# Filler matmuls between the transposes in the routing tail of the GIN phase, with a width parameter on `keep_busy`

A Trainium2 kernel in raw Bass, reviewed for correctness before it was run.

## The reference

~~~python
import numpy as np
import jax
import jax.numpy as jnp
def _softmax(x, axis=-1):
    return jax.nn.softmax(x, axis=axis)
def _gelu(x):
    return jax.nn.gelu(x, approximate=True)
def _silu(x):
    return jax.nn.silu(x)
def _sigmoid(x):
    return jax.nn.sigmoid(x)
def _layernorm(x, axis=-1, eps=1e-05):
    m = jnp.mean(x, axis=axis, keepdims=True)
    v = jnp.var(x, axis=axis, keepdims=True)
    return (x - m) / jnp.sqrt(v + eps)
def _scatter_add(tgt, idx, src, axis=0):
    return tgt.at[idx].add(src)
def _segment_sum(src, seg, n):
    return jax.ops.segment_sum(src, seg, n)
kernel_name = 'mk_gnn_ffn_d2_gnn_r32_20dd61'
def setup_inputs(seed: int=0):
    np.random.seed(seed)
    _w = jnp.asarray
    def _rec_inputs():
        import jax
        import jax.numpy as jnp
        _gk = jax.random.key(seed)
        x = -0.0002117 + 1 * jax.random.normal(jax.random.fold_in(_gk, 1), (3125, 256), jnp.float32)
        _s = jax.random.randint(jax.random.fold_in(_gk, 2), (25000,), 0, 3125, jnp.int32)
        _d = jax.random.randint(jax.random.fold_in(_gk, 3), (25000,), 0, 3125, jnp.int32)
        _loop = jnp.arange(3125, dtype=jnp.int32)
        src = jnp.concatenate([_s, _d, _loop])
        dst = jnp.concatenate([_d, _s, _loop])
        _o = jnp.argsort(dst, stable=True)
        src = src[_o]
        dst = dst[_o]
        edge_attr_4 = 0.00117183 + 1.0004 * jax.random.normal(jax.random.fold_in(_gk, 12), (53125, 4), jnp.float32)
        edge_attr_8 = -0.000615933 + 0.999959 * jax.random.normal(jax.random.fold_in(_gk, 13), (53125, 8), jnp.float32)
        node_vec1 = jax.random.uniform(jax.random.fold_in(_gk, 14), (3125, 1), jnp.float32, 0.0, 1)
        return (x, src, dst, edge_attr_4, edge_attr_8, node_vec1)
    x, src, dst, edge_attr_4, edge_attr_8, node_vec1 = _rec_inputs()
    def _L0_gnn_setup():
        import jax, jax.numpy as jnp
        import numpy as np
        N = 3125
        E = 50000
        D = 256
        BN_EPS = 1e-05
        key = jax.random.key(seed)
        ks = jax.random.split(key, 6)
        node_feats = jax.random.normal(ks[0], (N, D), dtype=jnp.float32)
        src = jax.random.randint(ks[1], (E,), 0, N, dtype=jnp.int64)
        dst = jax.random.randint(ks[2], (E,), 0, N, dtype=jnp.int64)
        eps = jnp.zeros((1,), dtype=jnp.float32)
        W1 = jax.random.normal(ks[3], (D, 2 * D), dtype=jnp.float32) * (1.0 / np.sqrt(D))
        b1 = jnp.zeros((2 * D,), dtype=jnp.float32)
        W2 = jax.random.normal(ks[4], (2 * D, D), dtype=jnp.float32) * (1.0 / np.sqrt(2 * D))
        b2 = jnp.zeros((D,), dtype=jnp.float32)
        gamma = jnp.ones((D,), dtype=jnp.float32)
        beta = jnp.zeros((D,), dtype=jnp.float32)
        return {'node_feats': node_feats, 'src': src, 'dst': dst, 'eps': eps, 'W1': W1, 'b1': b1, 'W2': W2, 'b2': b2, 'gamma': gamma, 'beta': beta}
    _L0_gnn_all = _L0_gnn_setup()
    _L0_gnn_in = {k: v for k, v in _L0_gnn_all.items() if k in ('eps', 'W1', 'b1', 'W2', 'b2', 'gamma', 'beta')}
    del _L0_gnn_all
    def _L0_ffn_setup():
        import jax, jax.numpy as jnp
        import numpy as np
        B, S, H, F, E, K = (8, 128, 256, 512, 16, 2)
        EPS = 1e-05
        key = jax.random.key(seed)
        ks = jax.random.split(key, 9)
        sc = 0.02
        return {'x': jax.random.normal(ks[0], (B, S, H), dtype=jnp.float32), 'gate_w': jax.random.normal(ks[1], (H, E), dtype=jnp.float32) * sc, 'gate_b': jnp.zeros((E,), dtype=jnp.float32), 'w1': jax.random.normal(ks[2], (E, H, F), dtype=jnp.float32) * sc, 'b1': jnp.zeros((E, F), dtype=jnp.float32), 'w2': jax.random.normal(ks[3], (E, F, H), dtype=jnp.float32) * sc, 'b2': jnp.zeros((E, H), dtype=jnp.float32), 'gamma': jnp.ones((H,), dtype=jnp.float32), 'beta': jnp.zeros((H,), dtype=jnp.float32)}
    _L0_ffn_all = _L0_ffn_setup()
    _L0_ffn_in = {k: v for k, v in _L0_ffn_all.items() if k in ('gate_w', 'gate_b', 'w1', 'b1', 'w2', 'b2', 'gamma', 'beta')}
    del _L0_ffn_all
    def _L1_gnn_setup():
        import jax, jax.numpy as jnp
        import numpy as np
        import math
        N = 30000
        E = 18750
        MUL = 64
        NES = 8
        FCN = 64
        NUM_NEIGHBORS = 20.0
        SILU_NORM = 1.679
        INV_SQRT3 = 1.0 / math.sqrt(3.0)
        def _split(x):
            return (x[:, :MUL], x[:, MUL:].reshape(-1, MUL, 3))
        key = jax.random.key(seed)
        ks = jax.random.split(key, 16)
        inp = {'node_input': jax.random.normal(ks[0], (N, 4 * MUL), jnp.float32), 'node_attr': jnp.ones((N, 1), jnp.float32), 'edge_src': jax.random.randint(ks[1], (E,), 0, N), 'edge_dst': jax.random.randint(ks[2], (E,), 0, N), 'edge_attr': jax.random.normal(ks[3], (E, 4), jnp.float32), 'edge_scalars': jax.random.normal(ks[4], (E, NES), jnp.float32), 'sc_w0': jax.random.normal(ks[5], (MUL, MUL), jnp.float32), 'sc_w1': jax.random.normal(ks[6], (MUL, MUL), jnp.float32), 'lin1_w0': jax.random.normal(ks[7], (MUL, MUL), jnp.float32), 'lin1_w1': jax.random.normal(ks[8], (MUL, MUL), jnp.float32), 'fc_w1': jax.random.normal(ks[9], (NES, FCN), jnp.float32), 'fc_w2': jax.random.normal(ks[10], (FCN, 4 * MUL), jnp.float32), 'lin2_w00': jax.random.normal(ks[11], (MUL, MUL), jnp.float32), 'lin2_w01': jax.random.normal(ks[12], (MUL, MUL), jnp.float32), 'lin2_w10': jax.random.normal(ks[13], (MUL, MUL), jnp.float32), 'lin2_w11': jax.random.normal(ks[14], (MUL, MUL), jnp.float32)}
        return inp
    _L1_gnn_all = _L1_gnn_setup()
    _L1_gnn_in = {k: v for k, v in _L1_gnn_all.items() if k in ('sc_w0', 'sc_w1', 'lin1_w0', 'lin1_w1', 'fc_w1', 'fc_w2', 'lin2_w00', 'lin2_w01', 'lin2_w10', 'lin2_w11')}
    del _L1_gnn_all
    def _L1_ffn_setup():
        import jax, jax.numpy as jnp
        import numpy as np
        C = 256
        HID = 1024
        E = 8
        TEMP = 1.0
        key = jax.random.key(seed)
        ks = jax.random.split(key, 7)
        x = jax.random.normal(ks[0], (8, 512, C), dtype=jnp.float32)
        W1 = jax.random.normal(ks[1], (C, HID), dtype=jnp.float32) * 0.02
        b1 = jnp.zeros((HID,), dtype=jnp.float32)
        Wg = jax.random.normal(ks[2], (HID, E), dtype=jnp.float32) * 0.02
        bg = jnp.zeros((E,), dtype=jnp.float32)
        Wd = jax.random.normal(ks[3], (E, HID, C), dtype=jnp.float32) * 0.02
        bd = jnp.zeros((E, C), dtype=jnp.float32)
        return {'x': x, 'W1': W1, 'b1': b1, 'Wg': Wg, 'bg': bg, 'Wd': Wd, 'bd': bd}
    _L1_ffn_all = _L1_ffn_setup()
    _L1_ffn_in = {k: v for k, v in _L1_ffn_all.items() if k in ('W1', 'b1', 'Wg', 'bg', 'Wd', 'bd')}
    del _L1_ffn_all
    return {'x': x, 'src': src, 'dst': dst, 'edge_attr_4': edge_attr_4, 'edge_attr_8': edge_attr_8, 'node_vec1': node_vec1, 'L0_gnn_eps': _L0_gnn_in['eps'], 'L0_gnn_W1': _L0_gnn_in['W1'], 'L0_gnn_b1': _L0_gnn_in['b1'], 'L0_gnn_W2': _L0_gnn_in['W2'], 'L0_gnn_b2': _L0_gnn_in['b2'], 'L0_gnn_gamma': _L0_gnn_in['gamma'], 'L0_gnn_beta': _L0_gnn_in['beta'], 'L0_ffn_gate_w': _L0_ffn_in['gate_w'], 'L0_ffn_gate_b': _L0_ffn_in['gate_b'], 'L0_ffn_w1': _L0_ffn_in['w1'], 'L0_ffn_b1': _L0_ffn_in['b1'], 'L0_ffn_w2': _L0_ffn_in['w2'], 'L0_ffn_b2': _L0_ffn_in['b2'], 'L0_ffn_gamma': _L0_ffn_in['gamma'], 'L0_ffn_beta': _L0_ffn_in['beta'], 'L1_gnn_sc_w0': _L1_gnn_in['sc_w0'], 'L1_gnn_sc_w1': _L1_gnn_in['sc_w1'], 'L1_gnn_lin1_w0': _L1_gnn_in['lin1_w0'], 'L1_gnn_lin1_w1': _L1_gnn_in['lin1_w1'], 'L1_gnn_fc_w1': _L1_gnn_in['fc_w1'], 'L1_gnn_fc_w2': _L1_gnn_in['fc_w2'], 'L1_gnn_lin2_w00': _L1_gnn_in['lin2_w00'], 'L1_gnn_lin2_w01': _L1_gnn_in['lin2_w01'], 'L1_gnn_lin2_w10': _L1_gnn_in['lin2_w10'], 'L1_gnn_lin2_w11': _L1_gnn_in['lin2_w11'], 'L1_ffn_W1': _L1_ffn_in['W1'], 'L1_ffn_b1': _L1_ffn_in['b1'], 'L1_ffn_Wg': _L1_ffn_in['Wg'], 'L1_ffn_bg': _L1_ffn_in['bg'], 'L1_ffn_Wd': _L1_ffn_in['Wd'], 'L1_ffn_bd': _L1_ffn_in['bd']}
def reference(x, src, dst, edge_attr_4, edge_attr_8, node_vec1, L0_gnn_eps, L0_gnn_W1, L0_gnn_b1, L0_gnn_W2, L0_gnn_b2, L0_gnn_gamma, L0_gnn_beta, L0_ffn_gate_w, L0_ffn_gate_b, L0_ffn_w1, L0_ffn_b1, L0_ffn_w2, L0_ffn_b2, L0_ffn_gamma, L0_ffn_beta, L1_gnn_sc_w0, L1_gnn_sc_w1, L1_gnn_lin1_w0, L1_gnn_lin1_w1, L1_gnn_fc_w1, L1_gnn_fc_w2, L1_gnn_lin2_w00, L1_gnn_lin2_w01, L1_gnn_lin2_w10, L1_gnn_lin2_w11, L1_ffn_W1, L1_ffn_b1, L1_ffn_Wg, L1_ffn_bg, L1_ffn_Wd, L1_ffn_bd):
    import jax
    import jax.numpy as jnp
    def _L0_gnn_ref(node_feats, src, dst, eps, W1, b1, W2, b2, gamma, beta):
        import jax, jax.numpy as jnp
        import numpy as np
        N = 3125
        E = 50000
        D = 256
        BN_EPS = 1e-05
        n = node_feats.shape[0]
        neigh = jax.ops.segment_sum(node_feats[src], dst, num_segments=n)
        h = (1.0 + eps) * node_feats + neigh
        h = jax.nn.relu(h @ W1 + b1) @ W2 + b2
        mean = jnp.mean(h, axis=0)
        var = jnp.mean(jnp.square(h - mean), axis=0)
        h = (h - mean) * jax.lax.rsqrt(var + BN_EPS) * gamma + beta
        return h
    def _L0_ffn_ref(x, gate_w, gate_b, w1, b1, w2, b2, gamma, beta):
        import jax, jax.numpy as jnp
        import numpy as np
        B, S, H, F, E, K = (8, 128, 256, 512, 16, 2)
        EPS = 1e-05
        gate_logits = x @ gate_w + gate_b
        topk_vals, topk_idx = jax.lax.top_k(gate_logits, K)
        topk_w = jax.nn.softmax(topk_vals, axis=-1)
        h = jax.nn.relu(jnp.einsum('bsh,ehf->bsef', x, w1) + b1)
        expert_out = jnp.einsum('bsef,efh->bseh', h, w2) + b2
        sel = jnp.take_along_axis(expert_out, topk_idx[:, :, :, None], axis=2)
        moe = jnp.sum(topk_w[..., None] * sel, axis=2)
        y = x + moe
        mu = jnp.mean(y, axis=-1, keepdims=True)
        var = jnp.var(y, axis=-1, keepdims=True)
        return (y - mu) / jnp.sqrt(var + EPS) * gamma + beta
    def _L1_gnn_ref(node_input, node_attr, edge_src, edge_dst, edge_attr, edge_scalars, sc_w0, sc_w1, lin1_w0, lin1_w1, fc_w1, fc_w2, lin2_w00, lin2_w01, lin2_w10, lin2_w11):
        import jax, jax.numpy as jnp
        import numpy as np
        import math
        N = 30000
        E = 18750
        MUL = 64
        NES = 8
        FCN = 64
        NUM_NEIGHBORS = 20.0
        SILU_NORM = 1.679
        INV_SQRT3 = 1.0 / math.sqrt(3.0)
        def _split(x):
            return (x[:, :MUL], x[:, MUL:].reshape(-1, MUL, 3))
        n = node_input.shape[0]
        inv_mul = 1.0 / math.sqrt(MUL)
        x0, x1 = _split(node_input)
        a = node_attr
        s0 = x0 @ sc_w0 * a * inv_mul
        s1 = jnp.einsum('nuc,uv->nvc', x1, sc_w1) * a[:, :, None] * inv_mul
        y0 = x0 @ lin1_w0 * a * inv_mul
        y1 = jnp.einsum('nuc,uv->nvc', x1, lin1_w1) * a[:, :, None] * inv_mul
        h = jax.nn.silu(edge_scalars @ fc_w1 * (1.0 / math.sqrt(NES))) * SILU_NORM
        w = h @ fc_w2 * (1.0 / math.sqrt(FCN))
        w_a, w_b, w_c, w_d = (w[:, :MUL], w[:, MUL:2 * MUL], w[:, 2 * MUL:3 * MUL], w[:, 3 * MUL:])
        xg0 = y0[edge_src]
        xg1 = y1[edge_src]
        ea0 = edge_attr[:, :1]
        ea1 = edge_attr[:, 1:4]
        mid0 = w_a * xg0 * ea0
        mid1 = w_b * jnp.einsum('euc,ec->eu', xg1, ea1) * INV_SQRT3
        mid2 = (w_c * xg0)[:, :, None] * ea1[:, None, :]
        mid3 = (w_d * ea0)[:, :, None] * xg1
        mids = jnp.concatenate([mid0, mid1, mid2.reshape(-1, 3 * MUL), mid3.reshape(-1, 3 * MUL)], axis=1)
        agg = jax.ops.segment_sum(mids, edge_dst, num_segments=n)
        agg = agg * (1.0 / math.sqrt(NUM_NEIGHBORS))
        z0a = agg[:, :MUL]
        z0b = agg[:, MUL:2 * MUL]
        z1a = agg[:, 2 * MUL:5 * MUL].reshape(n, MUL, 3)
        z1b = agg[:, 5 * MUL:].reshape(n, MUL, 3)
        inv2 = 1.0 / math.sqrt(2 * MUL)
        o0 = (z0a @ lin2_w00 + z0b @ lin2_w01) * a * inv2
        o1 = (jnp.einsum('nuc,uv->nvc', z1a, lin2_w10) + jnp.einsum('nuc,uv->nvc', z1b, lin2_w11)) * a[:, :, None] * inv2
        c_s = math.sin(math.pi / 8.0)
        c_x = math.cos(math.pi / 8.0)
        out0 = c_s * s0 + c_x * o0
        out1 = c_s * s1 + c_x * o1
        return jnp.concatenate([out0, out1.reshape(n, 3 * MUL)], axis=1)
    def _L1_ffn_ref(x, W1, b1, Wg, bg, Wd, bd):
        import jax, jax.numpy as jnp
        import numpy as np
        C = 256
        HID = 1024
        E = 8
        TEMP = 1.0
        orig_shape = x.shape
        xf = x.reshape(-1, orig_shape[-1])
        H = jax.nn.gelu(xf @ W1 + b1, approximate=False)
        probs = jax.nn.softmax((H @ Wg + bg) / TEMP, axis=-1)
        assign = jnp.argmax(probs, axis=-1)
        out = jnp.zeros_like(xf)
        for e in range(Wd.shape[0]):
            y = H @ Wd[e] + bd[e]
            sel = (assign == e)[:, None]
            out = out + jnp.where(sel, probs[:, e:e + 1] * y, 0.0)
        return out.reshape(orig_shape)
    x = x + _L0_gnn_ref(_layernorm(x, axis=-1), src, dst, L0_gnn_eps, L0_gnn_W1, L0_gnn_b1, L0_gnn_W2, L0_gnn_b2, L0_gnn_gamma, L0_gnn_beta)
    x = x + _L0_ffn_ref(_layernorm(x, axis=-1)[None], L0_ffn_gate_w, L0_ffn_gate_b, L0_ffn_w1, L0_ffn_b1, L0_ffn_w2, L0_ffn_b2, L0_ffn_gamma, L0_ffn_beta)[0]
    x = x + _L1_gnn_ref(_layernorm(x, axis=-1), node_vec1, src, dst, edge_attr_4, edge_attr_8, L1_gnn_sc_w0, L1_gnn_sc_w1, L1_gnn_lin1_w0, L1_gnn_lin1_w1, L1_gnn_fc_w1, L1_gnn_fc_w2, L1_gnn_lin2_w00, L1_gnn_lin2_w01, L1_gnn_lin2_w10, L1_gnn_lin2_w11)
    x = x + _L1_ffn_ref(_layernorm(x, axis=-1)[None], L1_ffn_W1, L1_ffn_b1, L1_ffn_Wg, L1_ffn_bg, L1_ffn_Wd, L1_ffn_bd)[0]
    return x
_drawn_inputs = setup_inputs
def setup_inputs(seed=0):
    import zlib
    import numpy as np
    out = dict(_drawn_inputs(seed))
    spreads = {'L0_gnn_b1': (0.0, 0.526),
     'L0_gnn_b2': (0.0, 0.8),
     'L0_gnn_gamma': (1.0, 0.2),
     'L0_gnn_beta': (0.0, 0.1),
     'L0_ffn_gate_b': (0.0, 0.275),
     'L0_ffn_b1': (0.0, 0.8),
     'L0_ffn_b2': (0.0, 0.1),
     'L0_ffn_gamma': (1.0, 0.2),
     'L0_ffn_beta': (0.0, 0.1),
     'L1_ffn_b1': (0.0, 0.8),
     'L1_ffn_bg': (0.0, 0.8),
     'L1_ffn_bd': (0.0, 0.8)}
    factors = {'L1_ffn_W1': 6.468, 'L1_ffn_Wg': 6.558, 'L1_ffn_Wd': 7.798}
    for name, (base, spread) in spreads.items():
        noise = np.random.default_rng([zlib.crc32(name.encode()), seed]).standard_normal(out[name].shape)
        drawn = base * np.exp(spread * noise) if base else spread * noise
        out[name] = jnp.asarray(drawn.astype(out[name].dtype))
    for name, factor in factors.items():
        out[name] = (out[name] * factor).astype(out[name].dtype)
    return out
~~~

## The kernel before

This version passed the check below.

Parts that the change does not touch are left out, as marked.

~~~python
from contextlib import ExitStack
import math
import concourse.bass as bass
from concourse import mybir
N, D = 3125, 256
E = 53125
P = 125
T = N // P
G = 5
NG = T // G
W = G * P
CUTS = [(0, 313), (313, W)]
SPANS = [(0, 112), (112, P)]
EC = E // P
ER = 25
EG = EC // ER
REC = 16
TAIL = 256
KC = 2
SB = KC * 128
NB = -(-E // SB)
NPAIR = NB + T - 1
HALVES = [(0, 128), (128, NB - 128)]
LANES = 256
WREC = D + 4
TOK = 128
EPS = 1e-5
MAGIC = 12582912.0
VALS = 128 * 6 + 800
OFF = 128 * 6
MUL = 64
INV_MUL = 1.0 / math.sqrt(MUL)
SILU_NORM = 1.679
C_S, C_X = math.sin(math.pi / 8.0), math.cos(math.pi / 8.0)
F32, BF16, I32, U32 = mybir.dt.float32, mybir.dt.bfloat16, mybir.dt.int32, mybir.dt.uint32
ALU, ACT, AX = mybir.AluOpType, mybir.ActivationFunctionType, mybir.AxisListType
ds = bass.ds
GNN_B1, GNN_B2, GNN_GAMMA, GNN_BETA, FFN0_B1, FFN1_B1 = 0, 4, 6, 8, 10, 74
VEC_ROWS = 82
GIN_HID = 512
class Kept:
    pass
HR = 6
class Phase:
# ... lines 45 to 52 left out
        self.spent += self.taken
        if what[0] is None and len(self.spent) > 70:
            self.nc.clear_and_free_semaphores(list(self.spent))
            self.nc.all_engine_barrier()
            self.spent.clear()
    def sb(self, name, shape, dt=F32):
        return self.ctx.enter_context(self.nc.sbuf_tensor(f"{self.name}_{name}", shape, dt))
    def ps(self, name, shape, dt=F32):
        return self.ctx.enter_context(self.nc.psum_tensor(f"{self.name}_ps_{name}", shape, dt))
    def sem(self, name):
        self.taken.append(self.nc.alloc_semaphore(f"{self.name}_{name}"))
        return self.taken[-1]
    def sems(self, name, n):
        return [self.sem(f"{name}{j}") for j in range(n)]
def pass_on(eng, gate):
    eng.sem_inc(gate, 1)
class GroupNorm:
    def __init__(self, ph):
        self.stats, self.mv = ph.sb("ln_stats", [128, G, 6]), ph.sb("ln_mv", [128, G, 2])
        self.std, self.rstd = ph.sb("ln_std", [128, G]), ph.sb("ln_rstd", [128, G])
        self.stats_done, self.mv_done = ph.sem("ln_stats_done"), ph.sem("ln_mv_done")
        self.std_done, self.rstd_done = ph.sem("ln_std_done"), ph.sem("ln_rstd_done")
        self.out_done, self.gate = ph.sem("ln_out_done"), ph.sem("ln_gate")
def group_stats(dve, k, ln, i, first=False):
    for j in range(G):
        dve.bn_stats(ln.stats[0:P, j, :], row(k.x_sb, i * G + j)).then_inc(ln.stats_done, 1)
    dve.wait_ge(ln.stats_done, i * G + G)
    if not first:
        dve.wait_ge(ln.out_done, i * G)
    pass_on(dve, ln.gate)
    for j in range(G):
        dve.bn_aggr(ln.mv[0:P, j, :], ln.stats[0:P, j, :]).then_inc(ln.mv_done, 1)
def group_root(act, k, ln, i):
    act.wait_ge(ln.mv_done, i * G + G)
    act.activation(ln.std[0:P, :], ln.mv[0:P, :, 1], ACT.Sqrt, bias=k.eps5[0:P, 0:1]).then_inc(ln.std_done, 1)
def group_rstd(dve, ln, i):
    dve.wait_ge(ln.std_done, i + 1)
    dve.reciprocal(ln.rstd[0:P, :], ln.std[0:P, :]).then_inc(ln.rstd_done, 1)
    dve.wait_ge(ln.mv_done, i * G + G)
    dve.wait_ge(ln.rstd_done, i + 1)
def group_tile(dve, k, ln, i, j, target):
    dve.tensor_scalar(target, row(k.x_sb, i * G + j), ln.mv[0:P, j, 0:1], ln.rstd[0:P, j:j + 1],
                      ALU.subtract, ALU.mult).then_inc(ln.out_done, 1)
def row(buf, at, lo=0, hi=None, parts=P):
    return buf[0:parts, ds(at, 1), lo:hi].rearrange("p o d -> p (o d)")
def keep_busy(pe, k, to, n):
    for i in range(n):
        pe.matmul(to, k.ident[:, :], k.iota[:, 0:256], start=(i == 0), stop=(i == n - 1))
def prepare(nc, k):
    BG = T * EG
    CW = 17
    chunks = [(c, min(128, BG - c)) for c in range(0, BG, 128)]
    with Phase(nc, "prep") as ph:
        rows, iota_i = ph.sb("rows", [VEC_ROWS, 128]), ph.sb("iota_i", [128, LANES], I32)
        dst_i, src_i = ph.sb("dst_i", [128, EC], I32), ph.sb("src_i", [128, EC], I32)
        ends, ends_tail = ph.sb("ends", [128, EC, 2], I32), ph.sb("ends_tail", [128, 2, 2], I32)
        ea4, ea8, rec = ph.sb("ea4", [128, EC, 4]), ph.sb("ea8", [128, EC, 8]), ph.sb("rec", [128, EC, REC])
        tail = ph.sb("tail", [128, 2 * REC])
        dst_f, fall, falls = ph.sb("dst_f", [128, EC]), ph.sb("fall", [128, EC]), ph.sb("falls", [128, 1])
        unsorted_i = ph.sb("unsorted", [128, 1], I32)
        tile_f, tile_h = ph.sb("tile_f", [128, EC]), ph.sb("tile_h", [128, EC], BF16)
        marks = ph.sb("marks", [128, T * EC], BF16)
        less = marks[:, 0:(T - 1) * EC].rearrange("p (t c) -> p t c", c=EC)
        tile_start, lane = ph.sb("tile_start", [128, T + 1]), ph.sb("lane", [128, 2])
        onehot = marks[:, :].rearrange("p (r t g) -> p r t g", r=ER, t=T)
        cum = ph.sb("cum", [128, ER + 1, BG], BF16)
        base, sel = ph.sb("base", [128, BG]), ph.sb("sel", [128, 2, BG])
        totals, totals_b = ph.sb("totals", [128, len(chunks)]), ph.sb("totals_b", [128, len(chunks), 128])
        pos_f, pos_i = ph.sb("pos_f", [128, EG, ER]), ph.sb("pos_i", [128, EC], I32)
        row_st, idx_st = ph.sb("row_st", [128, G, REC]), ph.sb("idx_st", [128, G], I32)
        ends_st = ph.sb("ends_st", [128, G, 2], I32)
        ends_t = [ph.sb(f"ends_t{h}", [128, 128, KC, 2], I32) for h in range(2)]
        ends_f = [ph.sb(f"ends_f{h}", [128, 128, KC, 2]) for h in range(2)]
        at_b, before_b = ph.sb("at_b", [128, T + 1]), ph.sb("before_b", [128, T + 1])
        pairs_n, some = ph.sb("pairs_n", [128, T]), ph.sb("some", [128, T])
        pair_end, shift, dshift = ph.sb("pair_end", [128, 2, T]), ph.sb("shift", [128, T]), ph.sb("dshift", [128, T])
        cmp, col = ph.sb("cmp", [128, 2, T]), ph.sb("col", [128, 2, 2])
        wide = ph.sb("wide", [128, 2, 2, 128])
        tile_row, block_row = ph.sb("tile_row", [128, 256]), ph.sb("block_row", [128, 256])
        chosen = ph.sb("chosen", [128, 2, NPAIR])
        stats, mv = ph.sb("stats", [128, T, 6]), ph.sb("mv", [128, T, 2])
        std, rstd, x_shift = ph.sb("std", [128, T]), ph.sb("rstd", [128, T]), ph.sb("x_shift", [128, T])
        below = ph.sb("below", [128, VALS])
        ps_small = ph.ps("small", [128, 4])
        ps_count = ph.ps("count", [128, T - 1, CW])
        ps_tot = ph.ps("tot", [128, 128])
        ps_wide = ph.ps("wide", [128, 512])
        ps_block, blocks_ready = ph.ps("block", [128, KC, 256]), ph.sem("blocks_ready")
        ps_two = [ph.ps(f"two{f}", [128, KC, NPAIR]) for f in range(2)]
        dst_in, src_in, ea_in, x_in = ph.sem("dst_in"), ph.sem("src_in"), ph.sems("ea_in", 2), ph.sems("x_in", NG)
        loaded, ident_zero, ident_made, zeroed, consts, dst_made, next_found, tail_made, spare_zero = (
            ph.sem(x) for x in ("loaded", "ident_zero", "ident_made", "zeroed", "consts", "dst_made", "next_found", "tail_made", "spare_zero"))
        step, iota_made, eps_made, lane_sum, falls_made, falls_sum, flag_made, less_made, counted = (
# ... lines 146 to 159 left out
        def _(sp):
# ... lines 161 to 170 left out
            for at, a in ((GNN_B1, k.L0_gnn_b1), (GNN_B2, k.L0_gnn_b2), (GNN_GAMMA, k.L0_gnn_gamma), (GNN_BETA, k.L0_gnn_beta),
                          (FFN0_B1, k.L0_ffn_b1), (FFN1_B1, k.L1_ffn_b1)):
                vec(at, a)
            for to, a in ((k.gate_b, k.L0_ffn_gate_b), (k.bg, k.L1_ffn_bg), (k.gamma, k.L0_ffn_gamma), (k.beta, k.L0_ffn_beta),
                          (k.eps, k.L0_gnn_eps)):
                sp.dma_start(to[:, :], a.partition_broadcast(128)).then_inc(loaded, 16)
            sp.wait_ge(flag_made, 1)
            unsorted = sp.value_load(unsorted_i[0:1, 0:1], min_val=0, max_val=E)
# ... lines 179 to 228 left out
        def _(pool):
            pool.memset(k.ident[:, :], 0.0).then_inc(ident_zero, 1)
            pool.iota(iota_i[:, :], pattern=[[1, LANES]], base=0, channel_multiplier=0).then_inc(consts, 1)
            pool.memset(k.ones[:, :], 1.0).then_inc(consts, 1)
            pool.memset(k.onesf[:, :], 1.0).then_inc(consts, 1)
            pool.wait_ge(ident_zero, 1)
            pool.affine_select(out=k.ident[:, :], in_=k.ident[:, :], compare_op=ALU.not_equal, fill=1.0, base=0,
                               pattern=[[-1, 128]], channel_multiplier=1).then_inc(ident_made, 1)
            pool.memset(below[:, :], 1.0).then_inc(zeroed, 1)
# ... lines 238 to 272 left out
        def _(pe):
            pe.wait_ge(consts, 3)
            pe.wait_ge(iota_made, 1)
            for c in range(2):
                last = pe.matmul(ps_small[:, c:c + 1], k.iota[0:1, c * 128:(c + 1) * 128], k.onesf[0:1, 0:1], start=True, stop=True)
            last.then_inc(lane_sum, 1)
            pe.wait_ge(ident_made, 1)
            pe.wait_ge(dst_made, 1)
            pe.matmul(ps_small[0:P - 1, 3:4], k.ident[0:P, 1:P], dst_f[0:P, 0:1], start=True, stop=True).then_inc(next_found, 1)
            pe.wait_ge(falls_made, 1)
            pe.matmul(ps_small[:, 2:3], k.onesf[0:P, :], falls[0:P, :], start=True, stop=True).then_inc(falls_sum, 1)
# ... lines 284 to 310 left out
            for q in range(2):
                for c in range(2):
                    at = q * 256 + c * 128
                    last = pe.matmul(ps_wide[:, at:at + 128], wide[:, q, c, :], k.ident[:, :], start=True, stop=True)
            last.then_inc(rows_ready, 1)
            pe.wait_ge(ends_made, 2)
            for h, (at, n) in enumerate(HALVES):
                for u in range(KC):
                    last = pe.matmul(ps_block[:, u, at:at + n], ends_f[h][0:n, :, u, 1], k.ident[0:n, 0:n], start=True, stop=True)
            last.then_inc(blocks_ready, 1)
            pe.wait_ge(chosen_made, 2)
# ... lines 322 to 325 left out
            pe.wait_ge(loaded, 16 * vec_loads)
            pe.transpose(ps_tot[:, 0:VEC_ROWS], rows[:, :], k.ident[0:VEC_ROWS, 0:VEC_ROWS]).then_inc(cols_ready, 1)
        @block.vector
        def _(dve):
# ... lines 330 to 335 left out
            dve.wait_ge(consts, 1)
            dve.tensor_copy(k.iota[:, :], iota_i[:, :]).then_inc(iota_made, 1)
            dve.tensor_copy(k.iota_h[:, :], iota_i[:, :]).then_inc(iota_made, 1)
            dve.wait_ge(dst_in, 32)
# ... lines 340 to 358 left out
            with dve.If(unsorted != 0):
# ... lines 360 to 367 left out
                for r in range(ER):
                    dve.tensor_tensor(onehot[0:P, r, :, :], view[:, r, :].unsqueeze(1).to_broadcast([P, T, EG]),
                                      k.iota[0:P, 0:T].unsqueeze(2).to_broadcast([P, T, EG]), ALU.is_equal).then_inc(onehot_made, 1)
                dve.wait_ge(onehot_made, ER)
                for r in range(ER):
# ... lines 373 to 450 left out
            for q in range(2):
                for c in range(2):
                    dve.tensor_copy(wide[:, q, c, :], col[:, q, c:c + 1].to_broadcast([128, 128])).then_inc(wide_made, 1)
            statistics(0)
            statistics(1)
# ... lines 456 to 482 left out
def sum_neighbours(nc, k, m):
    RING, OB, ZB, WB, RB = 32, 4, 3, 2, 6
    LAG = 4
    AHEAD = RING - T
    assert LAG < AHEAD
    QB = 4
    NW = NB // QB
    assert NW * QB == NB and NPAIR >= NB
    with Phase(nc, "sum") as ph:
# ... lines 492 to 496 left out
        hid = [ph.sb(f"hid{b}", [128, QB, 128]) for b in range(2)]
        wide = [ph.sb(f"wide{b}", [128, QB, KC, WREC]) for b in range(2)]
        ps_sum = [ph.ps(f"sum{b}", [128, D]) for b in range(ZB)]
        ps_lanes = ph.ps("lanes", [128, P])
# ... lines 501 to 515 left out
        def _(sp):
# ... lines 517 to 530 left out
            for g in range(NW):
                sp.wait_ge(w_kept, QB * (g + 1))
                sp.dma_start(k.edge_w[g * QB * SB:(g + 1) * QB * SB, :].rearrange("(b p u) w -> p b (u w)", b=QB, u=KC),
                             wide[g % 2][:, :, :, :].rearrange("p b u w -> p b (u w)")).then_inc(stored[g % 2], 16)
                if g + RB < NW:
                    load(g + RB)
# ... lines 537 to 565 left out
        def _(pe):
            def turn(g):
                pe.wait_ge(rec_in[g % RB], 16 * (g // RB + 1))
                if g >= 1:
                    pe.wait_ge(kept, g)
                pe.transpose(ps_t[:, :], rec[g % RB][:, :, :, :].rearrange("p b u w -> p (b u w)"), k.ident[:, :])\
                  .then_inc(turned, 1)
            def first_layer(g):
# ... lines 574 to 580 left out
            def second_layer(g, b):
# ... lines 582 to 585 left out
                pe.matmul(ps_w[q % WB][:, :, :].rearrange("p u d -> p (u d)"), hid[g % 2][:, b, :],
                          fc2[:, :, :, :].rearrange("p u k v -> p (u k v)"), start=True, stop=True).then_inc(w_sum, 1)
            pe.matmul(ps_lanes[:, :], k.onesf[0:1, :], k.iota[0:1, 0:P], start=True, stop=True).then_inc(lanes_made, 1)
            pe.wait_ge(fc_in, 16 * 10)
            pe.wait_ge(fc2_made, 8)
# ... lines 591 to 610 left out
        def _(act):
# ... lines 612 to 617 left out
            def keep_weights(g, b):
                q = g * QB + b
                to, r = wide[g % 2], rec[g % RB]
                if b == 0:
                    if g >= 2:
                        act.wait_ge(stored[g % 2], 16 * (g // 2))
                    act.activation(to[:, :, :, D:WREC], r[:, :, :, 9:13], ACT.Copy)
                act.wait_ge(w_sum, q + 1)
                for u in range(KC):
                    act.activation(to[:, b, u, 0:128], ps_w[q % WB][:, u, 0:128], ACT.Copy, scale=r[:, b, u, 8:9])
                act.activation(to[:, b, :, 128:D], ps_w[q % WB][:, :, 128:D], ACT.Copy).then_inc(w_kept, 1)
            act.wait_ge(fc_in, 16 * 10)
            act.wait_ge(fc1_zero, 2)
# ... lines 631 to 663 left out
def gin_and_route(nc, k, m):
    HC = GIN_HID // 128
    GROUPS = [range(i * G, i * G + G) for i in range(NG)]
    with Phase(nc, "gin") as ph:
# ... lines 668 to 683 left out
        ps_t = [ph.ps(f"t{s}", [128, 2, 128]) for s in range(2)]
        ps_h = [ph.ps(f"h{s}", [128, 512]) for s in range(4)]
        ps_o = [ph.ps(f"o{s}", [128, 512]) for s in range(2)]
        back, ps_l = ps_h[0:3], ps_h[3]
        ps_x = ps_t + [ps[:, 0:256].rearrange("p (q w) -> p q w", q=2) for ps in ps_o]
        BB, XB = len(back), len(ps_x)
# ... lines 690 to 790 left out
        def _(act):
# ... lines 792 to 795 left out
            def keep_hidden(i):
                for c, (a, b) in enumerate(CUTS):
                    for f in range(HC):
                        act.wait_ge(hid_sum, i * 2 * HC + c * HC + f + 1)
                        act.activation(hid[:, f, a:b], ps_h[f][:, 0:b - a], ACT.Relu,
                                       bias=k.cols[:, GNN_B1 + f:GNN_B1 + f + 1]).then_inc(hid_made, 1)
            def keep_out(i):
# ... lines 803 to 842 left out
        def _(pe):
            pe.wait_ge(k.gin_w_in, 48)
            def transposes(i, first=False):
                for j in range(G):
                    pe.wait_ge(h_made, i * G + j + 1)
                    if not first or j >= 2:
                        pe.wait_ge(kept, i * G + (j - 1 if j >= 2 else 0))
                    for f in range(2):
                        last = pe.transpose(ps_t[j % 2][:, f, 0:P], h[0:P, j, f * 128:(f + 1) * 128], k.ident[0:P, 0:P])
                    last.then_inc(turned, 1)
            def hidden(i):
                pe.wait_ge(kept, i * G + G)
                for c, (a, b) in enumerate(CUTS):
                    for f in range(HC):
                        if c:
                            pe.wait_ge(hid_made, i * 2 * HC + f + 1)
                        for q in range(2):
                            last = pe.matmul(ps_h[f][:, 0:b - a], w1[:, q, f * 128:(f + 1) * 128], h_t[:, q, a:b],
                                             start=(q == 0), stop=(q == 1))
                        last.then_inc(hid_sum, 1)
            def outputs(i, first=False):
                pe.wait_ge(hid_made, i * 2 * HC + 2 * HC)
                for c, (a, b) in enumerate(CUTS):
                    for f in range(2):
                        if c or not first:
                            pe.wait_ge(out_made, i * 4 + 2 * c + f - 1)
                        for q in range(HC):
                            last = pe.matmul(ps_o[f][:, 0:b - a], w2[:, q, f * 128:(f + 1) * 128], hid[:, q, a:b],
                                             start=(q == 0), stop=(q == HC - 1))
                        last.then_inc(out_sum, 1)
            transposes(0, first=True)
            hidden(0)
            transposes(1)
            outputs(0, first=True)
            hidden(1)
            with pe.Fori(2, NG) as i:
                transposes(i)
                outputs(i - 1)
                hidden(i)
            outputs(NG - 1)
            keep_busy(pe, k, ps_h[3][:, 0:256], 20)
            def turn_back(i):
                for t in GROUPS[i]:
                    pe.wait_ge(bn_made, t + 1)
                    if t >= BB:
                        pe.wait_ge(x_made, t - BB + 1)
                    for f in range(2):
                        last = pe.transpose(back[t % BB][0:P, f * 128:(f + 1) * 128], bn[:, t % (2 * G), f, :], k.ident[:, :])
                    last.then_inc(bn_turned, 1)
            def turn_rows(i):
                for t in GROUPS[i]:
                    pe.wait_ge(xn_made, t + 1)
                    if t >= XB:
                        pe.wait_ge(x_kept, t - XB + 1)
                    for q in range(2):
                        last = pe.transpose(ps_x[t % XB][:, q, 0:P], k.xn_sb[0:P, t, q * 128:(q + 1) * 128], k.ident[0:P, 0:P])
                    last.then_inc(x_turned, 1)
            def logits(i):
                for t in GROUPS[i]:
                    pe.wait_ge(x_kept, t + 1)
                    for q in range(2):
                        last = pe.matmul(ps_l[0:P, t * m.n:(t + 1) * m.n], x_t[:, t % G, q, :], gw[:, q, :], start=(q == 0), stop=(q == 1))
                    last.then_inc(logit_sum, 1)
            turn_back(0)
            turn_back(1)
            for i in range(NG):
                turn_rows(i)
                if i + 2 < NG:
                    turn_back(i + 2)
                logits(i)
def expert_blocks(n, picks):
    blocks = (N * picks + n * (TOK - 1)) // TOK
    return blocks + -blocks % 4
class Experts:
    def __init__(self, nc, ctx, name, n, picks, hid, last=False):
        self.last = last
        self.name, self.n, self.picks, self.hid = name, n, picks, hid
        self.cols = T * picks
        self.blocks, self.run = expert_blocks(n, picks), TOK
        def sb(what, shape, dt=F32):
            return ctx.enter_context(nc.sbuf_tensor(f"{name}_{what}", shape, dt))
        self.onehot = sb("onehot", [128, n, self.cols], BF16)
        self.prob = sb("prob", [128, self.cols])
        self.token = sb("token", [128, self.blocks], I32)
        self.place = sb("place", [128, self.blocks], I32)
        self.block_expert = sb("block_expert", [128, self.blocks], I32)
        self.bias_in = nc.alloc_semaphore(f"{name}_bias_in")
        self.wide = hid + D + 1 if last else D + 2
        self.rows = nc.dram_tensor(f"{name}_rows", [N, self.wide], F32, kind="Internal").ap()
        if not last:
            self.pick1 = sb("pick1", [128, self.blocks])
            self.raw_in = nc.alloc_semaphore(f"{name}_raw_in")
            self.results = nc.dram_tensor(f"{name}_results", [picks * N + self.blocks * TOK, D], F32, kind="Internal").ap()
    def hold_weights(self, nc, ctx):
        self.bias = ctx.enter_context(nc.sbuf_tensor(f"{self.name}_bias", [128, self.n, D], F32))
    def hold_table(self, nc, ctx):
        self.table_raw = ctx.enter_context(nc.sbuf_tensor(f"{self.name}_table_raw", [128, 2, 2, 128], F32))
def pick_slots(nc, k, m, bias_dram):
    n, cols, run = m.n, m.cols, m.run
    width, runs, MID = n * cols, m.blocks * (TOK // m.run), (TOK - 1) / 2
    cuts = [(a, min(a + 8, n)) for a in range(0, n, 8)]
    chunks = [(c, min(128, width - c)) for c in range(0, width, 128)]
    full = width // 128
    half = [(0, (cols + 3) // 4 * 2), ((cols + 3) // 4 * 2, cols)]
    BY_ACT = 20 if m.picks == 2 else 12
    HEAD, STEP = 8, 5
    with Phase(nc, f"{m.name}_slots") as ph:
# ... lines 950 to 976 left out
        def _(pe):
            pe.matmul(ps_small[:, 0:1], k.iota[0:1, 0:128], k.onesf[0:1, 0:1], start=True, stop=True).then_inc(lane_made, 1)
            for c, (at, w) in enumerate(chunks):
                last = pe.matmul(ps_tot[0:w, c:c + 1], flat[0:P, at:at + w], k.ones[0:P, 0:1], start=True, stop=True)
# ... lines 981 to 1009 left out
            last.then_inc(placed, 1)
            keep_busy(pe, k, ps_idle[:, :], 5)
        @block.scalar
        def _(act):
# ... lines 1014 to 1030 left out
        def _(sp):
            with nc.allow_non_contiguous_dma(reason="3125 words or pairs of words, once"):
                for a, b in SPANS:
                    if m.last:
                        to, what = m.rows[:, m.hid + D:m.hid + D + 1].rearrange("(t p) o -> p (t o)", p=P)[a:b, :], m.prob[a:b, :]
                    else:
                        to = m.rows[:, D:D + 2].rearrange("(t p) q -> p t q", p=P)[a:b, :, :]
                        what = m.prob[a:b, :].rearrange("p (t q) -> p t q", q=2)
                    sp.dma_start(to, what).then_inc(prob_stored, 16)
            for e in range(n // 2):
                sp.dma_start(m.bias[:, e, :], bias_dram[e:e + 1, :].rearrange("o d -> (o d)").partition_broadcast(128)).then_inc(m.bias_in, 16)
# ... lines 1042 to 1050 left out
        def _(dve):
# ... lines 1052 to 1069 left out
            dve.tensor_scalar(lane_at[:, :], k.iota_h[:, 0:TOK], -MID, None, ALU.add)
            chain(dve.tensor_scalar(spare[:, :], k.iota[:, 0:m.blocks], float(TOK), float(m.picks * N), ALU.mult, ALU.add))
            chain(dve.tensor_scalar(spare[:, :], spare[:, :], lane_one[:, 0:1], None, ALU.add))
            dve.wait_ge(start_ready, 1)
# ... lines 1074 to 1093 left out
            for a, b in half:
                wide = [P, b - a, m.blocks]
                dve.tensor_tensor(by_home[0:P, a:b, :], k.iota_h[0:P, 0:m.blocks].unsqueeze(1).to_broadcast(wide),
                                  home_h[0:P, a:b].unsqueeze(2).to_broadcast(wide), ALU.is_equal).then_inc(by_home_made, 1)
            chain(dve.scalar_tensor_tensor(lane_h[0:P, :], home_h[0:P, :], float(-TOK), slot_f[0:P, :], ALU.mult, ALU.add))
            dve.wait_ge(end_turned, 1)
            chain(dve.tensor_copy(end_col[0:n, :], ps_small[0:n, 1:2]))
            dve.tensor_scalar(past[0:n, :], k.iota[0:n, 0:runs], end_col[0:n, :], None, ALU.is_ge).then_inc(past_made, 1)
            own = slice(BY_ACT * m.picks, cols)
            dve.wait_ge(by_home_made, 2)
# ... lines 1104 to 1123 left out
def run_experts(nc, k, m, w1_dram, bias_row, function, beta=None):
    HC = m.hid // 128
    S, R, LEAD = 4, 8, 6
    with Phase(nc, f"{m.name}_run") as ph:
        w1 = [ph.sb(f"w1_{s}", [128, 2, m.hid]) for s in range(S)]
        rows = [ph.sb(f"rows{s}", [128, m.wide]) for s in range(R)]
        rows_t = [ph.sb(f"rows_t{b}", [128, 2, TOK]) for b in range(2)]
        hid = [ph.sb(f"hid{b}", [128, HC, TOK]) for b in range(2)]
        res = [ph.sb(f"res{s}", [128, D]) for s in range(S)]
        HB = HC // 4
        ps_t = [ph.ps(f"t{b}", [128, 2, TOK]) for b in range(2)]
        ps_h = [[ph.ps(f"h{b}{c}", [128, 4, TOK]) for c in range(HB)] for b in range(2)]
        ps_r, ps_idle = [ph.ps(f"r{b}", [128, D]) for b in range(2)], ph.ps("idle", [128, 256])
        w1_in, stored, rows_in = (ph.sems(x, S if x != "rows_in" else R) for x in ("w1_in", "stored", "rows_in"))
# ... lines 1138 to 1159 left out
        def _(pe):
            def hidden(n):
# ... lines 1162 to 1166 left out
                for c in range(HC):
                    for q in range(2):
                        last = pe.matmul(ps_h[b][c // 4][:, c % 4, :], w1[s][:, q, c * 128:(c + 1) * 128],
                                         rows_t[b][:, q, :], start=(q == 0), stop=(q == 1))
                    if c % 4 == 3:
                        last.then_inc(hid_sum, 1)
            def result(n):
# ... lines 1174 to 1182 left out
                last.then_inc(res_sum, 1)
            keep_busy(pe, k, ps_idle[:, :], 11)
            for n in range(m.blocks + 2):
                if 1 <= n <= m.blocks:
                    hidden(n - 1)
                if n < m.blocks:
# ... lines 1189 to 1191 left out
                    for q in range(2):
                        last = pe.transpose(ps_t[n % 2][:, q, :], rows[n % R][:, q * 128:(q + 1) * 128], k.ident[:, :])
                    last.then_inc(turned, 1)
                if n >= 2:
                    result(n - 2)
        @block.scalar
        def _(act):
            def turn(i, first=False):
                for s in range(S):
# ... lines 1201 to 1204 left out
                    for c in range(HC):
                        if c % 4 == 0:
                            act.wait_ge(hid_sum, n * HB + c // 4 + 1)
                            pass_on(act, gate)
                        last = act.activation(hid[b][:, c, :], ps_h[b][c // 4][:, c % 4, :], function,
                                              bias=k.cols[:, ds(bias_row + c + e * HC, 1)])
                    last.then_inc(hid_made, 1)
# ... lines 1212 to 1276 left out
def best_of(dve, chain, logit, best, score, place, onehot, n, iota_down):
    wide = [P, T, n]
    chain(dve.tensor_reduce(best, logit, AX.X, ALU.max))
    chain(dve.tensor_tensor(score, logit, best.unsqueeze(2).to_broadcast(wide), ALU.is_equal))
    chain(dve.tensor_tensor(score, score, iota_down.unsqueeze(1).to_broadcast(wide), ALU.mult))
    chain(dve.tensor_reduce(place, score, AX.X, ALU.max))
    chain(dve.tensor_tensor(onehot, iota_down.unsqueeze(1).to_broadcast(wide), place.unsqueeze(2).to_broadcast(wide), ALU.is_equal))
def make_iota_down(dve, chain, k, down, n):
    chain(dve.tensor_scalar(down, k.iota[0:P, 0:n], -1.0, float(n), ALU.mult, ALU.add))
def store_rows(sp, k, table, spread, stored, gate):
    with sp.Fori(0, NG) as i:
# ... lines 1288 to 1294 left out
def combine_table(nc, k, m):
    TB, XB, YB = 3, 4, 3
    with Phase(nc, "table") as ph:
# ... lines 1298 to 1408 left out
        def _(act):
# ... lines 1410 to 1419 left out
            def normalise(i):
# ... lines 1421 to 1423 left out
                for j in range(G):
                    x, to = k.x_sb[0:P, i * G + j, :], xs[i % 2][0:P, j, :]
                    shift, rstd = x_shift[0:P, i % 2, j:j + 1], x_rstd[0:P, i % 2, j:j + 1]
                    act.activation(to[:, 0:MUL], x[:, 0:MUL], ACT.Identity, bias=shift, scale=rstd).then_inc(xs_made, 1)
                    act.activation(to[:, MUL:D].rearrange("p (c u) -> p c u", c=3), vectors_apart(x), ACT.Identity, bias=shift, scale=rstd)\
                       .then_inc(xs_made, 1)
            def keep(t):
# ... lines 1431 to 1456 left out
        def _(pe):
            def turn(t):
# ... lines 1459 to 1461 left out
                for q in range(2):
                    last = pe.transpose(ps_t[t % TB][:, q, 0:P], xs[t // G % 2][0:P, t % G, q * 128:(q + 1) * 128], k.ident[0:P, 0:P])
                last.then_inc(turned, 1)
            def products(t):
# ... lines 1466 to 1481 left out
def sum_messages(nc, k):
    RING, LAG = 32, 3
    assert NB % 2 == 0
    AHEAD = RING - T
    assert LAG + 2 < AHEAD
    RS, MB, ZB, XB = 4, 4, 6, 3
    LAST = NPAIR // 2 - 3
    assert LAST % RS == LAST % MB == 1 and LAST % XB == 2
    CH = 2 * KC
    NST = NPAIR // 2
    assert NST * 2 == NPAIR
    with Phase(nc, "msg") as ph:
        FACTOR = C_X / math.sqrt(20.0) / math.sqrt(2 * MUL)
# ... lines 1495 to 1559 left out
        def _(act):
            rest = k.agg[:, T // 2:T, :].rearrange("p t d -> p (t d)")
            act.activation(rest, k.ident[:, 0:1].to_broadcast([128, (T - T // 2) * 2 * D]), ACT.Copy, scale=0.0).then_inc(rest_zero, 1)
            for s in range(NST):
                act.wait_ge(masked, s + 1)
# ... lines 1565 to 1573 left out
        def _(pe):
            pe.matmul(ps_lanes[:, :], k.onesf[0:1, :], k.iota[0:1, 0:P], start=True, stop=True).then_inc(lanes_made, 1)
            for s in range(NST):
                pe.wait_ge(scaled_made, s + 1)
# ... lines 1578 to 1651 left out
def update_and_route(nc, k, m):
    UB = 3
    HC = m.hid // 128
    H2, HB = 2 * HC, 2
    GROUPS = [range(i * G, i * G + G) for i in range(NG)]
    with Phase(nc, "route1") as ph:
        QS, QW = 4, 32
# ... lines 1659 to 1670 left out
        ps_o = ps_t
        ps_h = [ph.ps(f"h{s}", [128, 512]) for s in range(HB)]
        ps_l = [ph.ps(f"l{c}", [128, 512]) for c in range(2)]
        ps_r = [ph.ps(f"r{b}", [128, 512]) for b in range(2)]
        ring = ps_r + ps_h
        def row_bank(t, h):
            return (ps_h if t % G % 2 else ps_r)[h]
        w_in, turned, kept, hid_sum, hid_made, logit_sum, logit_made = (
            ph.sem(x) for x in ("w_in", "turned", "kept", "hid_sum", "hid_made", "logit_sum", "logit_made"))
# ... lines 1680 to 1704 left out
        def _(dve):
# ... lines 1706 to 1743 left out
            dve.memset(wg[:, :, :], 0.0).then_inc(wg_zero, 1)
            dve.tensor_copy(join[:, :], k.ident[:, 0:m.n]).then_inc(join_made, 1)
            for q in range(1, QS):
                dve.wait_ge(join_made, q)
                dve.tensor_tensor(join[:, :], join[:, :], k.ident[:, q * QW:q * QW + m.n], ALU.add).then_inc(join_made, 1)
            normalise(0)
            for t in GROUPS[1]:
# ... lines 1751 to 1838 left out
        def _(pe):
# ... lines 1840 to 1846 left out
            def agg_turn(t):
                claim(free_r[t % 2])
                for q in range(4):
                    last = pe.transpose(ps_r[t % 2][:, q * 128:q * 128 + P], k.agg[0:P, t, q * 128:(q + 1) * 128], k.ident[0:P, 0:P])
                last.then_inc(agg_turned, 1)
                free_r[t % 2].append((agg_kept, t + 1))
# ... lines 1853 to 1868 left out
            def turn(tiles):
                for t in tiles:
# ... lines 1871 to 1873 left out
                    for q in range(2):
                        last = pe.transpose(ps_t[t % 2][:, q, 0:P], xs[0:P, t % G, q * 128:(q + 1) * 128], k.ident[0:P, 0:P])
                    last.then_inc(turned, 1)
            def hidden(i):
# ... lines 1878 to 1897 left out
            def rows(tiles):
                for t in tiles:
                    j = t % G
                    for h in range(2):
# ... lines 1902 to 1904 left out
                        for c in range(4):
                            last = pe.transpose(row_bank(t, h)[0:P, c * 128:(c + 1) * 128], hid[:, 4 * h + c, j * P:(j + 1) * P], k.ident[:, :])
                        last.then_inc(row_turned, 1)
            update(GROUPS[0])
# ... lines 1909 to 1931 left out
def run_second_experts(nc, k, m):
    HC = m.hid // 128
    S, R, LEAD = 4, 6, 4
    X, PROB = m.hid, m.hid + D
# ... lines 1936 to 2015 left out
_NAMES = ['x', 'src', 'dst', 'edge_attr_4', 'edge_attr_8', 'node_vec1', 'L0_gnn_eps', 'L0_gnn_W1', 'L0_gnn_b1',
# ... lines 2017 to 2021 left out
def build(nc, inputs, out, stop=99):
# ... lines 2023 to 2030 left out
    with ExitStack() as ctx:
        def sb(name, shape, dt=F32):
            return ctx.enter_context(nc.sbuf_tensor(name, shape, dt))
# ... lines 2034 to 2053 left out
        def dram(name, shape, dt=F32):
            return nc.dram_tensor(name, shape, dt, kind="Internal").ap()
# ... lines 2056 to 2058 left out
        k.recs_stored = nc.alloc_semaphore("recs_stored")
        k.gin_w_in = nc.alloc_semaphore("gin_w_in")
# ... lines 2061 to 2064 left out
        k.x_put = nc.alloc_semaphore("x_put")
        with ExitStack() as held:
            k.xn_sb = held.enter_context(nc.sbuf_tensor("xn0", [128, T, D], F32))
# ... lines 2068 to 2070 left out
            m.w2_in = nc.alloc_semaphore("ffn0_w2_in")
            with nc.sbuf_tensor("ffn0_w2", [128, m.n, m.hid // 128, D], F32) as m.w2:
                with nc.sbuf_tensor("agg0", [128, T, D], F32) as k.agg, nc.sbuf_tensor("gin_w1", [128, 2, GIN_HID], F32) as k.gin_w1, \
                        nc.sbuf_tensor("gin_w2", [128, GIN_HID // 128, D], F32) as k.gin_w2, nc.sbuf_tensor("gate_w", [128, 2, 16], F32) as k.gate_w:
# ... lines 2075 to 2085 left out
        with ExitStack() as held:
            k.agg = held.enter_context(nc.sbuf_tensor("agg1", [128, T, 2 * D], F32))
            k.up_w = held.enter_context(nc.sbuf_tensor("up_w", [128, 4, 128], F32))
            k.x_back = [nc.alloc_semaphore(f"x_back{i}") for i in range(NG)]
            sum_messages(nc, k)
            m = Experts(nc, held, "ffn1", 8, 1, 1024, last=True)
            k.wd = held.enter_context(nc.sbuf_tensor("wd", [128, m.n, m.hid // 128, D], F32))
            k.wd_in = nc.alloc_semaphore("wd_in")
            k.row_stored = [nc.alloc_semaphore(f"row_stored{r}") for r in range(HR)]
# ... lines 2095 to 2098 left out
def kernel(**inputs):
# ... lines 2100 to 2105 left out
    for name in _NAMES:
        a = _np.ascontiguousarray(inputs[name])
        arrays[f"in_{name}"] = a
        aps.append(nc.dram_tensor(f"in_{name}", a.shape, _mybir.dt.from_np(a.dtype), kind="ExternalInput").ap())
    out = nc.dram_tensor("out_0", (N, D), F32, kind="ExternalOutput").ap()
# ... lines 2111 to 2114 left out
~~~

## The change

The tail of `gin_and_route` issues short bursts of transposes with waits between them, so TensorE goes idle and its clock can fall back. The change follows each tile's transposes in `turn_back` and `turn_rows` with two dummy matmuls that keep the array active. `keep_busy` gains a `wide` argument so the dummies can be 112 columns. They write columns 400 to 511 of `ps_h[3]`, which the router logits leave unused.

~~~diff
--- before.py
+++ after.py
@@ -94,11 +94,11 @@
     dve.tensor_scalar(target, row(k.x_sb, i * G + j), ln.mv[0:P, j, 0:1], ln.rstd[0:P, j:j + 1],
                       ALU.subtract, ALU.mult).then_inc(ln.out_done, 1)
 def row(buf, at, lo=0, hi=None, parts=P):
     return buf[0:parts, ds(at, 1), lo:hi].rearrange("p o d -> p (o d)")
-def keep_busy(pe, k, to, n):
+def keep_busy(pe, k, to, n, wide=256):
     for i in range(n):
-        pe.matmul(to, k.ident[:, :], k.iota[:, 0:256], start=(i == 0), stop=(i == n - 1))
+        pe.matmul(to, k.ident[:, :], k.iota[:, 0:wide], start=(i == 0), stop=(i == n - 1))
 def prepare(nc, k):
     BG = T * EG
     CW = 17
     chunks = [(c, min(128, BG - c)) for c in range(0, BG, 128)]
@@ -888,16 +888,18 @@
                         pe.wait_ge(x_made, t - BB + 1)
                     for f in range(2):
                         last = pe.transpose(back[t % BB][0:P, f * 128:(f + 1) * 128], bn[:, t % (2 * G), f, :], k.ident[:, :])
                     last.then_inc(bn_turned, 1)
+                    keep_busy(pe, k, ps_h[3][:, 400:512], 2, 112)
             def turn_rows(i):
                 for t in GROUPS[i]:
                     pe.wait_ge(xn_made, t + 1)
                     if t >= XB:
                         pe.wait_ge(x_kept, t - XB + 1)
                     for q in range(2):
                         last = pe.transpose(ps_x[t % XB][:, q, 0:P], k.xn_sb[0:P, t, q * 128:(q + 1) * 128], k.ident[0:P, 0:P])
                     last.then_inc(x_turned, 1)
+                    keep_busy(pe, k, ps_h[3][:, 400:512], 2, 112)
             def logits(i):
                 for t in GROUPS[i]:
                     pe.wait_ge(x_kept, t + 1)
                     for q in range(2):
~~~

## The check

The check is the build for the chip, then a run in the instruction-level simulator with its race detector on. The run must end, and the outputs must be finite and agree with the reference within bounds. The ways it can end:

A. it passes
B. a data race: two accesses to the same memory (SBUF, PSUM or DRAM) that nothing orders, a PSUM bank conflict among them
C. a semaphore race: a wait that different increments can meet, or an increment or clear that is not ordered with a wait and can change what the wait sees
D. deadlock or hang: instructions wait on each other for ever, whether the build finds the cycle, the simulator stops, or the run times out
E. NaN or inf turns up in an output or on the way
F. wrong values: finite, but they differ from the reference by more than the check allows
G. a read of memory that was never written or still holds another tile's data, or an access out of bounds
H. the build refuses the kernel: no space, an operand or instruction that the hardware rules do not allow, or a check of the builder such as low-precision accumulation
I. the chip stops the program with an error

## The review, before the run

**Columns of `ps_h[3]`.** This bank is also `ps_l` (`back, ps_l = ps_h[0:3], ps_h[3]`). Logits go to `ps_l[0:P, t * m.n:(t + 1) * m.n]`. The gate has 16 experts (`gate_w` is `[128, 2, 16]`) and T = 25, so logits fill columns 0 to 399. The filler writes 400 to 511, so no logit is overwritten. The highest byte is 2048, so the output stays inside one bank.

**Shapes and operands.** With `wide=112` the moving operand is `k.iota[:, 0:112]` and the output is `[128, 112]`, so they agree. `k.iota` has 256 columns and is written in `prepare`, as is `k.ident`. Both are finite fp32. Other callers keep the default of 256.

**Written-bits.** Each filler pair begins with `start=True`. By the Trainium skill's "PSUM — Partial Sum Buffer", that clears the bits of the whole bank in the written quadrants but leaves the data. An open logit group would therefore lose its partial sum. None is open: `logits` issues q=0 and q=1 back to back, with `start=(q == 0), stop=(q == 1)`. The filler sits in `turn_back` and `turn_rows`, which are called before or after `logits(i)`, never inside it. Finished logits keep their values. Each later logit tile already cleared the earlier tiles' bits in the version that passed.

**Earlier readers of the bank.** ScalarE's `keep_hidden` reads `ps_h[f]`. Before its matmuls, `outputs(NG - 1)` waits for `hid_made` at `i * 2 * HC + 2 * HC`, the full count. Every ReLU read of `ps_h[3]` is therefore complete before the existing 20-matmul `keep_busy`, and before the new ones.

**Other banks.** `back` uses `ps_h[0:3]`. `ps_x` uses `ps_t` and the `ps_o` banks. The filler touches none of them.

**Semaphores.** The filler increments nothing and waits for nothing. `last.then_inc(bn_turned, 1)` and `last.then_inc(x_turned, 1)` are still attached to the transposes, before the filler. The counts are still one per tile, 25 each, and `logit_sum` is unchanged. No new cycle of waits is possible. The cost is 25 × 2 × 2 = 100 more PE instructions.

**Later readers of the bank: the place that deserves the least trust.** The code that reads `ps_l` is not shown. The same PSUM page says a TensorE write and a read by another engine in one bank and quadrant collide even at disjoint columns, so the separate columns do not protect here. The PE order is `turn_rows(i)`, `turn_back(i + 2)`, `logits(i)`. If the reader took logits group by group, it could read group 0 while `turn_rows(1)` runs its filler in that bank.

Two points speak against a group-wise reader. First, `logits(i)` waits only for `x_kept`, with no wait for a reader of earlier groups. A group-wise reader would therefore normally have met the writes of `logits(i + 1)` in the version that passed. It could escape if, for example, the same engine read group i before producing `x_kept` for group i + 1.

Second, `best_of` works on `wide = [P, T, n]`, all 25 tiles at once. That fits a single biased read after `logit_sum` reaches 25. The last filler is in `turn_rows(NG - 1)` and precedes `logits(NG - 1)` on PE, so such a wait also covers every filler. The page says matmuls complete in program order.

**Numerics.** No filler result is consumed, provided the reader stops at column 400 as the layout implies.

Chances: A 82%, B 12%, C 1%, D 1%, E 0.5%, F 2%, G 0.5%, H 1%, I 0%.

Forecast: A

## The result

The version passed the check. It also gave the right result on a Trainium2 chip.

## An earlier try

An earlier version of this change failed with a data race:

~~~text
PsumBankConflict: PSUM bank conflict (core 0): DVE READ(gin_ps_o1) and the earlier PE WRITE(gin_ps_o1) both use PSUM bank 7, partitions 0-31, and nothing orders them: the earlier instruction is PE instruction #1240 and engine DVE is only synchronized with PE instructions through #1236. Two engines may not access one 2048-byte PSUM bank within the same 32-partition quadrant at the same time, reads included and whether or not their bytes overlap (here partitions 0-127 on PE and 0-127 on DVE): the bank is one single-ported RAM per partition and the hardware does not arbitrate. On trn2 the NEFF runs to completion and NRT reports TRAINIUM_NC_ERROR_TYPE_PSUM_COLLISION (NRT_EXEC_COMPLETED_WITH_ERR, code 1004), a colliding read can return corrupted data and a colliding Activation or DVE write is mostly dropped; measured for every pairing of a PE write, an Activation read or write and a DVE read or write in one block, clean across quadrants and across banks. Order the two with a semaphore wait, or put them on different banks. (neuron-cc's scheduler fences such pairs, in a pass concourse does not run; Tile serializes the accesses to each PSUM bank.)
[cut]
~~~

From that version to this one:

~~~diff
--- before.py
+++ after.py
@@ -89,21 +89,21 @@
     dve.wait_ge(ln.std_done, i + 1)
     dve.reciprocal(ln.rstd[0:P, :], ln.std[0:P, :]).then_inc(ln.rstd_done, 1)
     dve.wait_ge(ln.mv_done, i * G + G)
     dve.wait_ge(ln.rstd_done, i + 1)
 def group_tile(dve, k, ln, i, j, target):
     dve.tensor_scalar(target, row(k.x_sb, i * G + j), ln.mv[0:P, j, 0:1], ln.rstd[0:P, j:j + 1],
                       ALU.subtract, ALU.mult).then_inc(ln.out_done, 1)
 def row(buf, at, lo=0, hi=None, parts=P):
     return buf[0:parts, ds(at, 1), lo:hi].rearrange("p o d -> p (o d)")
-def keep_busy(pe, k, to, n):
+def keep_busy(pe, k, to, n, wide=256):
     for i in range(n):
-        pe.matmul(to, k.ident[:, :], k.iota[:, 0:256], start=(i == 0), stop=(i == n - 1))
+        pe.matmul(to, k.ident[:, :], k.iota[:, 0:wide], start=(i == 0), stop=(i == n - 1))
 def prepare(nc, k):
     BG = T * EG
     CW = 17
     chunks = [(c, min(128, BG - c)) for c in range(0, BG, 128)]
     with Phase(nc, "prep") as ph:
         rows, iota_i = ph.sb("rows", [VEC_ROWS, 128]), ph.sb("iota_i", [128, LANES], I32)
         dst_i, src_i = ph.sb("dst_i", [128, EC], I32), ph.sb("src_i", [128, EC], I32)
         ends, ends_tail = ph.sb("ends", [128, EC, 2], I32), ph.sb("ends_tail", [128, 2, 2], I32)
         ea4, ea8, rec = ph.sb("ea4", [128, EC, 4]), ph.sb("ea8", [128, EC, 8]), ph.sb("rec", [128, EC, REC])
@@ -883,34 +883,34 @@
             keep_busy(pe, k, ps_h[3][:, 0:256], 20)
             def turn_back(i):
                 for t in GROUPS[i]:
                     pe.wait_ge(bn_made, t + 1)
                     if t >= BB:
                         pe.wait_ge(x_made, t - BB + 1)
                     for f in range(2):
                         last = pe.transpose(back[t % BB][0:P, f * 128:(f + 1) * 128], bn[:, t % (2 * G), f, :], k.ident[:, :])
                     last.then_inc(bn_turned, 1)
+                    keep_busy(pe, k, ps_h[3][:, 400:512], 2, 112)
             def turn_rows(i):
                 for t in GROUPS[i]:
                     pe.wait_ge(xn_made, t + 1)
                     if t >= XB:
                         pe.wait_ge(x_kept, t - XB + 1)
                     for q in range(2):
                         last = pe.transpose(ps_x[t % XB][:, q, 0:P], k.xn_sb[0:P, t, q * 128:(q + 1) * 128], k.ident[0:P, 0:P])
                     last.then_inc(x_turned, 1)
-                    keep_busy(pe, k, ps_o[1][:, 256:512], 1)
+                    keep_busy(pe, k, ps_h[3][:, 400:512], 2, 112)
             def logits(i):
                 for t in GROUPS[i]:
                     pe.wait_ge(x_kept, t + 1)
                     for q in range(2):
                         last = pe.matmul(ps_l[0:P, t * m.n:(t + 1) * m.n], x_t[:, t % G, q, :], gw[:, q, :], start=(q == 0), stop=(q == 1))
                     last.then_inc(logit_sum, 1)
-                    keep_busy(pe, k, ps_o[1][:, 256:512], 1)
             turn_back(0)
             turn_back(1)
             for i in range(NG):
                 turn_rows(i)
                 if i + 2 < NG:
                     turn_back(i + 2)
                 logits(i)
 def expert_blocks(n, picks):
     blocks = (N * picks + n * (TOK - 1)) // TOK
~~~

## Which parts matter

Each of these was run through the same check:

- the change without its part at lines 892 to 892 (from `def turn_rows(i):`) of the kernel before: passed the check
- the change without its part at lines 900 to 900 (from `def logits(i):`) of the kernel before: passed the check

## Why

**The bank that each signal releases.** This is the place an earlier try decides. In both loops the increment sits on the transposes, and the filler follows it: `last.then_inc(x_turned, 1)`, then `keep_busy(pe, k, ps_h[3][:, 400:512], 2, 112)`. A consumer that waits for a tile's `x_turned` is ordered after that tile's transposes and the PE work before them; that wait does not cover the filler that follows.

The earlier try had `keep_busy(pe, k, ps_o[1][:, 256:512], 1)` there, and after `logits` tiles too. The list `ps_x = ps_t + [... for ps in ps_o]` makes the first 256 columns of `ps_o[1]` the last of the four transpose buffers. The columns were disjoint, but the bank was shared. The tool reported `DVE READ(gin_ps_o1)` against `PE WRITE(gin_ps_o1)` in bank 7, with DVE synchronized only through PE #1236 and the write at #1240. The message does not say which trip or which of the two filler places wrote #1240.

Now the filler writes `ps_h[3]`. Neither `back` (`ps_h[0:3]`) nor `ps_x` (`ps_t` and `ps_o`) contains it. The readers released by `bn_turned` and `x_turned` work in other banks, so the late filler does not meet them.

**ReLU reads of `ps_h[3]`.** `outputs(NG - 1)` waits for `hid_made` at 4 × 8 + 8 = 40. `keep_hidden` increments it 8 times per group over 5 groups, so all 40 reads are done. The filler comes later on PE.

**Logit values.** Logits use 25 × 16 = 400 columns, 0 to 399; the filler uses 400 to 511. At columns 256 to 367, the fillers of `turn_rows(4)` would have overwritten finished logits of tiles 16 to 19 (not run).

The filler's `start=True` clears written-bits across the bank, but each logit pair runs back to back inside `logits`, with no filler between q=0 and q=1. On a chip, a filler between those two would have let q=1 overwrite the first half of the sum (not run).

**The reader of the logits.** Its lines are left out. In PE order the last filler belongs to `turn_rows(NG - 1)`, and `logits(NG - 1)` comes after it. A reader that waits for `logit_sum` at 25 is thereby ordered after every filler as well. `best_of`, with its `[P, T, n]` shape, fits such a reader.

This version has no filler after a logit tile. Had that one stayed, moved to `ps_h[3]`, the filler after the last `logit_sum` increment would have had nothing ordering it before that reader (not run).

**Counts and shapes.** The filler neither waits nor increments, so `bn_turned` and `x_turned` still rise by one per tile. With `wide=112` the moving operand and the output are both 112 columns; the default of 256 would not have matched (not run).

**Parts left out.** With either filler removed the kernel still passes, so neither depends on the other.

**Not settled.** The exact wait before the logit read is not shown; the passing race detector says only that nothing unordered was found. Nothing shown measures whether the fillers save time.

## On a chip

The version also gave the right result on a Trainium2 chip, so the run there agrees with the simulator's pass. Whether two 112-column fillers per tile keep the array's clock up stays open: the Trainium skill's "TensorE: Matmul & The Clock Gate" says that the clock follows recent activity, and no timing is shown.

## The review in hindsight

The forecast was right. Two steps carried it. "The filler touches none of them", said of `back` and `ps_x`, is exactly what the earlier try got wrong with `ps_o[1]`. The review also noted that the increments are "still attached to the transposes, before the filler".

It did not join these two facts. Because the filler runs after the signal, it must stay out of every bank that the signal hands over. From the placement the review drew that the counts are unchanged, not which banks the filler has to avoid.

On the logits it looked past the disjoint columns to the bank. It counted 400 columns and used PE order to show that the last filler precedes `logits(NG - 1)`. The wait of the reader lay in lines left out, so inferring one read after all 25 tiles from `best_of` and from the passing earlier version was the most the code allowed, and the 12% for a race was a fair remainder.

## What to carry to other kernels

When filler work is added after an instruction that carries a semaphore increment, a wait for that increment does not order the consumer after the filler. Put the filler in a PSUM bank that this consumer does not touch; unused columns of the consumer's own bank are not enough, as the earlier try's bank conflict shows. Then list every access of another engine to the chosen bank. For each filler and each such access in the same phase, check that something orders the two, such as a wait for that access to finish ahead of the filler, as with the ReLU reads here, or the filler's place in engine order before the matmul or transpose whose own increment the access waits for. Check too that the filler overwrites no live columns and that its `start=True` does not fall inside an open accumulation group of that bank.
